# A change to a kernel

A Trainium2 kernel in raw Bass. Each change is traced through the code before it is run; then its result is given, and at the end why.

## The inputs

The reference program's inputs, by name, type and shape:

~~~text
x: float32 [4096, 128]
adj: int32 [4096, 4096]
L0_gnn_w_qkv: float32 [128, 384]
L0_gnn_w_proj: float32 [128, 128]
L0_gnn_b_proj: float32 [128]
L0_gnn_w1: float32 [128, 512]
L0_gnn_b1: float32 [512]
L0_gnn_w2: float32 [512, 128]
L0_gnn_b2: float32 [128]
L0_gnn_g1: float32 [128]
L0_gnn_be1: float32 [128]
L0_gnn_g2: float32 [128]
L0_gnn_be2: float32 [128]
L1_gnn_Wt: float32 [64, 128]
L1_gnn_bt: float32 [64]
L1_gnn_Wa: float32 [1, 64]
L1_gnn_ba: float32 [1]
L1_gnn_Wp: float32 [128, 64]
L1_gnn_bp: float32 [128]
L1_gnn_gamma: float32 [128]
L1_gnn_beta: float32 [128]
~~~

## The kernel

This version passes the check below. Parts that the changes do not touch are left out, as marked.

~~~python
from contextlib import ExitStack
import concourse.bass as bass
from concourse import mybir
F32 = mybir.dt.float32
BF16 = mybir.dt.bfloat16
I32 = mybir.dt.int32
ALU = mybir.AluOpType
ACT = mybir.ActivationFunctionType
AX = mybir.AxisListType
ds = bass.ds
P = 128
D = 128
H, HD = 8, 16
HG = H // 2
CH = 512
SUB = CH // P
VW = HD + 1
RT = 32
FF = 512
HID = 64
# ... lines 21 to 24 left out
EPS = 1e-5
SLOTS = 6
LEAD = 4
MRING = 8
MGROUP = 4
MAHEAD = 4
def gnn_kernel(nc, x, adj, adj_t, wq_rows, wk_rows, wv, w_proj, b_proj, w1, b1, w2, b2, g1, be1, g2, be2,
               Wt, wt_t, bt, Wa, ba, wp2, bp, gamma, beta, out):
    N = x.shape[0]
    NT, NC = N // P, N // CH
    TLS = 2 * NC * NT
# ... lines 36 to 38 left out
    m_dram = nc.dram_tensor("mask_t", (NC, P, NT, CH), BF16).ap()
    a_dram = nc.dram_tensor("attn_t", (NC, P, 2, CH), F32).ap()
    shift_dram = nc.dram_tensor("shift_t", (3 * H, N), BF16).ap()
    with ExitStack() as ctx:
        def sb(name, shape, dt):
            return ctx.enter_context(nc.sbuf_tensor(name, shape, dt))
        def sem(name):
            return ctx.enter_context(nc.semaphore(name))
# ... lines 47 to 50 left out
        m01 = sb("m01", [P, MRING, CH], BF16)
        acc_sb = sb("acc_sb", [P, 2, CH], F32)
        tail_words = sb("tail_words", [P, 3840], F32)
        q_shift = sb("q_shift", [P, 2, N], BF16)
# ... lines 55 to 61 left out
        cols = sb("cols", [P, 16], F32)
        small = sb("small", [P, 8, 16], F32)
        flag = sb("flag", [P, 2], I32)
        ps = ctx.enter_context(nc.psum_tensor("ps", [P, 8, CH], F32))
        k_pack = kq[:, 0:4 * N].rearrange("p (g i n) -> p g i n", g=2, i=2)
        q_pack = kq[:, 4 * N:10 * N].rearrange("p (g i n) -> p g i n", g=2, i=3)
        edges = kq[:, :].rearrange("p (s t q) -> p s t q", s=5, t=NT // 2)
        bank16 = [ps[:, b, :].bitcast(BF16) for b in range(8)]
        pool_words = probs[:, :, :, :].rearrange("p a b c -> p (a b c)")
# ... lines 71 to 119 left out
        scored = sem("scored")
        premasked = sem("premasked")
        opened = sem("opened")
# ... lines 123 to 125 left out
        acc_copied = [sem("acc_copied0"), sem("acc_copied1")]
        acc_stored = sem("acc_stored")
        def taker(*areas):
            at = [0, 0]
            def take(*shape):
                n = 1
                for s in shape:
                    n *= s
                if at[1] + n > areas[at[0]].shape[1]:
                    at[0], at[1] = at[0] + 1, 0
                    assert at[0] < len(areas)
                words = areas[at[0]]
                at[1] += n
                assert at[1] <= words.shape[1]
                v = words[:, at[1] - n:at[1]]
                return v.rearrange("p (a b) -> p a b", b=shape[-1]) if len(shape) > 1 else v
# ... lines 142 to 149 stand in the diff
        bproj_r, b2_r, bp_r, gamma_r, beta_r = lb(D), lb(D), lb(D), lb(D), lb(D)
        bt_r, wa_r, ba_r = lb(HID + 1), lb(HID), lb(1)
# ... lines 152 to 168 stand in the diff
        NM = FF // P
        HALF = NT // 2
        ERING = 5
        B_FF, B_OUT, B_ACC, B_TURN, B_HID, B_PROJ = 0, 2, 3, 5, 6, 7
        tail_in = sem("tail_in")
        acc_in = [sem("acc_in0"), sem("acc_in1")]
        wa_made, wa_copied, bt_step = sem("wa_made"), sem("wa_copied"), sem("bt_step")
# ... lines 176 to 178 left out
        projected = sem("projected")
# ... lines 180 to 185 stand in the diff
        hid_done, hid_made, hsum_made = sem("hid_done"), sem("hid_made"), sem("hsum_made")
        h_hi_made, h_rest_made, h_mid_made, h_lo_made = (sem("h_hi_made"), sem("h_rest_made"), sem("h_mid_made"),
                                                         sem("h_lo_made"))
        hsum_zeroed = sem("hsum_zeroed")
        edges_in = [sem(f"edges_in{u}") for u in range(ERING)]
        edges_used = sem("edges_used")
# ... lines 192 to 205 stand in the diff
                sp.wait_ge(xb_made, c - 1)
# ... lines 207 to 218 stand in the diff
                             (wa_c[0:HID, :], Wa.rearrange("a b -> b a"))):
                sp.dma_start(dst, src).then_inc(tail_in, 16)
            for r, v in ((bproj_r, b_proj), (b2_r, b2), (bp_r, bp), (gamma_r, gamma), (beta_r, beta),
                         (bt_r[:, 0:HID], bt), (wa_r, Wa.rearrange("a b -> (a b)")), (ba_r, ba)):
                sp.dma_start(r, v.rearrange("(a n) -> a n", a=1).to_broadcast([P, v.shape[0]])).then_inc(tail_in, 16)
# ... lines 224 to 227 left out
                sp.dma_start(dst, src.rearrange("(p a) -> p a", a=1)).then_inc(tail_in, 16)
# ... lines 229 to 266 stand in the diff
                pool.wait_ge(x2_made, c + 1)
                nc.gpsimd.tensor_tensor(x2_sb[:, c * SUB:(c + 1) * SUB, :], x2, per_row(bp_r), ALU.add)\
                    .then_inc(x2b_made, 1)
            def hidden_sum(c):
                pool.wait_ge(hid_made, c + 1)
                if c == 0:
                    pool.wait_ge(hsum_zeroed, 1)
                else:
# ... lines 275 to 283 stand in the diff
                x2_bias(i)
                if i + 1 < NC:
                    x1_bias(i + 1)
                if i + 2 < NC:
                    input_bias(i + 2)
                if i >= 1:
# ... lines 290 to 311 stand in the diff
                    act.wait_ge(projected, c)
                nc.scalar.activation(attT, ps[:, B_TURN, :], ACT.Copy).then_inc(attT_made, 1)
# ... lines 314 to 325 left out
            def turned_x2(c):
# ... lines 327 to 329 left out
                nc.scalar.activation(x2T, ps[:, B_HID, :], ACT.Copy).then_inc(x2T_made, 1)
            def hidden_high(c):
                act.wait_ge(hid_made, c + 1)
                nc.scalar.activation(h3[:, c * SUB:(c + 1) * SUB, 0:HID], hid[:, :, 0:HID], ACT.Copy)\
                    .then_inc(h_hi_made, 1)
            def hidden_middle(c):
                act.wait_ge(h_rest_made, c + 1)
# ... lines 337 to 342 stand in the diff
                gelu(i, 1)
# ... lines 344 to 358 left out
            hidden_middle(NC - 1)
# ... lines 360 to 385 stand in the diff
            dve.wait_ge(bt_step, 1)
            nc.vector.tensor_reduce(bt_r[:, HID:HID + 1], small[:, 0:4, :], AX.XY, ALU.add).then_inc(bt_step, 1)
            dve.wait_ge(bt_step, 2)
            nc.vector.tensor_tensor(bt_r[:, HID:HID + 1], bt_r[:, HID:HID + 1], ba_r, ALU.add).then_inc(bt_step, 1)
            def normalise_att(c):
# ... lines 391 to 395 left out
                nc.vector.reciprocal(rl.rearrange("p (a h) -> p a h", h=HG),
                                     t[:, :, :, :, HD].rearrange("p g s h -> p (g s) h")).then_inc(rl_made, 1)
# ... lines 398 to 407 left out
            def first_sum(c):
                dve.wait_ge(projected, c + 1)
                dve.wait_ge(xb_made, c + 1)
# ... lines 411 to 427 stand in the diff
                    dve.wait_ge(h2_turned, c)
                for s in range(SUB):
                    last = nc.vector.tensor_scalar(h2[:, s, :], x1[:, s, :], mv2[:, s, 0:1],
                                                   rstd2[:, s:s + 1], ALU.subtract, ALU.mult)
                last.then_inc(h2_made, 1)
            def second_sum(c):
# ... lines 434 to 438 left out
                nc.vector.tensor_tensor(x2, by_tile(B_OUT), x1b, ALU.add).then_inc(x2_made, 1)
# ... lines 440 to 447 left out
            def hidden_parts(c):
                at = slice(c * SUB, (c + 1) * SUB)
# ... lines 450 to 455 left out
            def hidden_low(c):
                at = slice(c * SUB, (c + 1) * SUB)
                dve.wait_ge(h_mid_made, c + 1)
# ... lines 459 to 467 stand in the diff
                if i + 1 < NC:
                    first_sum(i + 1)
                    normalise_x1(i + 1)
# ... lines 471 to 483 left out
            nc.vector.tensor_tensor(e1, s_row, mx, ALU.subtract)
            nc.vector.tensor_scalar(e0, mx, -1.0, NEG, ALU.mult, ALU.add).then_inc(row_step, 1)
# ... lines 486 to 502 stand in the diff
                                               op0=ALU.mult, op1=ALU.add).then_inc(den_step, 1)
                dve.wait_ge(den_step, 4 * j + 2)
                nc.vector.reciprocal(den, den).then_inc(den_step, 1)
                dve.wait_ge(den_step, 4 * j + 3)
# ... lines 507 to 552 stand in the diff
                                                   acc[c % 2][:, g, s * P:(s + 1) * P], identf[:, :])
                last.then_inc(acc_turned, 1)
            def turn_att(c):
# ... lines 556 to 558 left out
                for s in range(SUB):
                    last = nc.tensor.transpose(ps[:, B_TURN, s * P:(s + 1) * P],
                                               att[:, s * H:(s + 1) * H, :].rearrange("p h d -> p (h d)"),
                                               identf[:, :])
                last.then_inc(att_turned, 1)
            def project(c):
# ... lines 565 to 572 stand in the diff
                pe.wait_ge(h2_made, c + 1)
# ... lines 574 to 577 left out
            def turn_x2(c):
                pe.wait_ge(x2_made, c + 1)
                if c >= 1:
                    pe.wait_ge(hid_made, c)
                else:
                    pe.wait_ge(wa_copied, 1)
                for s in range(SUB):
                    last = nc.tensor.transpose(ps[:, B_HID, s * P:(s + 1) * P], x2[:, s, :], identf[:, :])
                last.then_inc(x2_turned, 1)
# ... lines 587 to 603 left out
            def hidden(c):
                pe.wait_ge(x2T_made, c + 1)
                for s in range(SUB):
# ... lines 607 to 615 stand in the diff
                ff1(i, (0, 1))
# ... lines 617 to 626 left out
                if i + 1 < NC:
# ... lines 628 to 652 stand in the diff
                pe.wait_ge(x2_made, NC)
                for s in range(SUB):
# ... lines 655 to 694 stand in the diff
        def gm_part(n):
            gm_used[0] += n
            return pool_words[:, gm_used[0] - n:gm_used[0]]
# ... lines 698 to 790 left out
        def phase_end(eng, n):
            eng.drain().then_inc(phase, 1)
            eng.wait_ge(phase, 5 * n)
# ... lines 794 to 798 left out
        def _(sp):
# ... lines 800 to 804 left out
            def store_mask(G):
                sp.wait_ge(mask_made, MGROUP * (G + 1))
                c, t, at = G * MGROUP // NT, G * MGROUP % NT, (G % 2) * MGROUP
                sp.dma_start(m_dram[c, :, t:t + MGROUP, :], m01[:, at:at + MGROUP, :])\
                    .then_inc(mask_stored[G % 2], 16)
            def store_acc(c):
                for g in range(2):
                    sp.wait_ge(acc_copied[g], c + 1)
                    sp.dma_start(a_dram[c, :, g, :], acc_sb[:, g, :]).then_inc(acc_stored, 16)
# ... lines 814 to 818 left out
            for k, v in enumerate((g1, be1)):
                sp.dma_start(cols[:, k:k + 1], v.rearrange("(p a) -> p a", a=1)).then_inc(params_in, 16)
# ... lines 821 to 828 left out
            for G in range(GROUPS):
                store_mask(G)
                if G + 2 < GROUPS:
# ... lines 832 to 844 stand in the diff
            nc.gpsimd.memset(ident[:, :], 0.0)
# ... lines 846 to 853 left out
            nc.gpsimd.memset(cols[:, 9:10], EPS).then_inc(ident_zeroed, 1)
# ... lines 855 to 859 left out
            def root(j):
                at = slice(j * SUB, j * SUB + SUB)
                pool.wait_ge(var_made, j + 1)
                nc.gpsimd.tensor_scalar(rstd[:, at], mv[:, at, 1], EPS, None, ALU.add).then_inc(eps_added, 1)
# ... lines 864 to 866 left out
            def squares(j):
                at = slice(j * CH, j * CH + CH)
# ... lines 869 to 874 left out
            def low_part(j):
                at = slice(j * CH, j * CH + CH)
# ... lines 877 to 879 left out
            def make_mask(X):
                G = X // MGROUP
# ... lines 882 to 901 left out
            def post_mask(k):
                pr = probs[:, k % SLOTS, 0, 0:CH]
                pool.wait_ge(opened, k + 1)
                pool.wait_ge(mask_made, k // 2 + 1)
                nc.gpsimd.tensor_tensor(pr, pr, m01[:, (k // 2) % MRING, :], ALU.mult).then_inc(postmasked, 1)
            for k in range(TLS):
# ... lines 908 to 914 stand in the diff
            act.wait_ge(params_in, 80)
            def norm_turned(j):
# ... lines 917 to 919 left out
                nc.scalar.activation(hT[:, j % 2, :], ps[:, j % 2, :], ACT.Identity, bias=cols[:, 1:2],
                                     scale=cols[:, 0:1]).then_inc(hT_made, 1)
            def high_parts(j):
                at = slice(j * CH, j * CH + CH)
                for i in range(4):
# ... lines 925 to 929 left out
                    nc.scalar.activation(hi, ps[:, 2 + i, :], ACT.Copy).then_inc(hi_made, 1)
            def middle_parts(j):
                at = slice(j * CH, j * CH + CH)
# ... lines 933 to 950 left out
            def exp_direct(k):
                act.wait_ge(scored, k + 1)
                if k >= SLOTS:
                    act.wait_ge(pv_done, k - SLOTS + 1)
                nc.scalar.activation(probs[:, k % SLOTS, 0, 0:CH], ps[:, bank(k, 0), :], ACT.Exp, scale=UNIT)\
                    .then_inc(opened, 1)
            def exp_rest(k):
                pr = probs[:, k % SLOTS, :, :].rearrange("p a n -> p (a n)")[:, CH:HG * CH]
                act.wait_ge(premasked, 2 * k + 2)
                nc.scalar.activation(pr, pr, ACT.Exp, scale=UNIT).then_inc(exped, 1)
            for k in range(TLS + 1):
                if k < TLS:
# ... lines 963 to 969 stand in the diff
            def statistics(j):
# ... lines 971 to 987 left out
            def rests(j):
                at = slice(j * CH, j * CH + CH)
# ... lines 990 to 998 left out
            def low_parts(j):
                at = slice(j * CH, j * CH + CH)
# ... lines 1001 to 1045 left out
            def pre_mask(k, hh, n):
                b = bank(k, hh)
                dve.wait_ge(scored, k + 1)
# ... lines 1049 to 1053 left out
                nc.vector.scalar_tensor_tensor(out=pr, in0=m.to_broadcast([P, n, CH]), scalar=1.0,
                                               in1=ps[:, b:b + n, :], op0=ALU.subtract, op1=ALU.add)\
                    .then_inc(premasked, 1)
            def copy_acc(c, g):
                dve.wait_ge(pv_done, 2 * NT * (c + 1) - 1 + g)
                if c > 0:
                    dve.wait_ge(acc_stored, 32 * c)
                nc.vector.tensor_copy(acc_sb[:, g, :], ps[:, 6 + g, :]).then_inc(acc_copied[g], 1)
            for k in range(TLS):
                pre_mask(k, 1, 1)
                done = k - LEAD - 1 - 2 * NT + 2
# ... lines 1065 to 1074 stand in the diff
            def turn_x(j):
                pe.wait_ge(xn_made, j + 1)
# ... lines 1077 to 1095 left out
            def sum_squares(j):
                for i in range(4):
                    pe.wait_ge(sq_made, 4 * j + i + 1)
                    for s in range(SUB):
                        at = i * NT + j * SUB + s
# ... lines 1101 to 1123 left out
            def scores(k, shifted):
                c, t, g = k // (2 * NT), k % (2 * NT) // 2, k % 2
                keys, queries = slice(t * P, (t + 1) * P), slice(c * CH, (c + 1) * CH)
                if shifted:
                    pe.wait_ge(mask_made, k // 2 + 1)
                if k > 0:
                    pe.wait_ge(opened, k)
                    pe.wait_ge(premasked, 2 * k - 1)
                if shifted:
                    for hh in range(HG):
                        nc.tensor.matmul(ps[:, bank(k, hh), :], big_i[:, :], m01[:, (k // 2) % MRING, :],
                                         start=True, stop=False)
                        nc.tensor.matmul(ps[:, bank(k, hh), :], ones_b[rows(hh), :], low_big[rows(hh), :],
                                         start=False, stop=False)
                    for hh in range(HG):
                        nc.tensor.matmul(ps[:, bank(k, hh), :], ones_b[rows(hh), :], q_shift[rows(hh), g, queries],
                                         start=False, stop=False)
                for i in range(3):
                    for hh in range(HG):
                        last = nc.tensor.matmul(ps[:, bank(k, hh), :], k_pack[rows(hh), g, i % 2, keys],
                                                q_pack[rows(hh), g, i, queries],
                                                start=i == 0 and not shifted, stop=i == 2)
                last.then_inc(scored, 1)
            def products(k):
                c, t, g = k // (2 * NT), k % (2 * NT) // 2, k % 2
                if t == 0 and c > 0:
                    pe.wait_ge(acc_copied[g], c)
                pe.wait_ge(exped, k + 1)
                pe.wait_ge(postmasked, k + 1)
                for hh in range(HG):
                    h = g * HG + hh
                    last = nc.tensor.matmul(ps[RT * hh:RT * hh + VW, 6 + g, :],
                                            v_sb[:, t, h * VW:(h + 1) * VW],
                                            probs[:, k % SLOTS, hh // 2, (hh % 2) * CH:(hh % 2 + 1) * CH],
# ... lines 1158 to 1166 stand in the diff
            too_large = pe.value_load(flag[0:1, 0:1], min_val=0, max_val=1)
            with pe.If(too_large > 0):
# ... lines 1169 to 1176 stand in the diff
def kernel(**inputs):
# ... lines 1178 to 1184 left out
    for at, name in enumerate(("wq_rows", "wk_rows")):
# ... lines 1186 to 1198 left out
~~~

## The check

Each version is built for the chip and then run in the instruction-level simulator with its race detector on. The run must end, and the outputs must be finite and agree with the reference within bounds. A version can fail by a data race, a semaphore race, a deadlock, NaN or inf, wrong values, a read of memory that it has not written, or a refusal by the build. The simulator fills memory that was never written with NaN and refuses most reads of bytes that still belong to an earlier tile. The race detector takes semaphore waits and drains, with what follows from them, as order. Queue order serves between TensorE's matmuls and transposes, except in the row-tile case below; on another engine it does not order a compute instruction's write after an earlier compute instruction's read, whatever the distance. It also counts as data races, when nothing orders them, two engines on one PSUM bank and 32-partition quadrant, reads included; two matmuls from different row tiles of one tiling mode into one bank and quadrant; and two Pool instructions in which different Q7 cores both read or both write the same 16 partitions, the cores being counted from each operand's start partition. A wait on an engine's compute instruction covers its earlier compute instructions. Most reads of SBUF or PSUM bytes last written under another tensor's name are refused, padding included.

## Change 1, to the kernel above

~~~diff
--- before.py
+++ after.py
@@ -142,8 +142,9 @@
             return take
         v_words = v_sb[:, :, :].rearrange("p t k -> p (t k)")
         adj_words = adj_in[:, :, :, :].rearrange("p a t q -> p (a t q)").bitcast(F32)
-        m_words = m01[:, :, :].rearrange("p s q -> p (s q)").bitcast(F32)
-        wb = taker(pool_words, v_words, adj_words, m_words)
+        q_words = q_shift[:, :, :].rearrange("p g n -> p (g n)").bitcast(F32)
+        eb = taker(adj_words, q_words)
+        wb = taker(pool_words, v_words)
         lb = taker(tail_words)
         w1_sb, w2_sb, wp_sb, wp2_sb = lb(FF), lb(FF // P, D), lb(D), lb(D)
         wt_aug, wt_raw, wa_c = lb(HID + 2), lb(D), lb(1)
@@ -152,17 +153,17 @@
         b1_c, g2_c, be2_c = lb(FF // P), lb(1), lb(1)
         x2_sb = wb(NT, D)
         h3 = wb(NT * 96).bitcast(BF16).rearrange("p (t k) -> p t k", k=3 * HID)
-        acc, xr, xb = [lb(2, CH), wb(2, CH)], [lb(SUB, D), wb(SUB, D)], [wb(SUB, D), wb(SUB, D)]
-        att, attT, x1 = wb(SUB * H, HD), wb(CH), wb(SUB, D)
-        ff = wb(FF // P, CH)
-        h2, h2T, x2 = wb(SUB, D), wb(CH), wb(SUB, D)
-        x1b, x2T = wb(SUB, D), wb(CH)
-        hid, rest_h, hsum = wb(SUB, HID + 1), wb(SUB, HID), wb(SUB, HID)
+        acc, xr, xb = [lb(2, CH), eb(2, CH)], [lb(SUB, D), eb(SUB, D)], [eb(SUB, D), eb(SUB, D)]
+        att, attT, x1 = eb(SUB * H, HD), eb(CH), eb(SUB, D)
+        x1b, h2, h2T = eb(SUB, D), eb(SUB, D), eb(CH)
+        ff, hsum, onesf = eb(FF // P, CH), eb(SUB, HID), eb(P)
+        bn2, mv2, rl, rstd2 = eb(SUB, 6), eb(SUB, 2), eb(2 * SUB * HG), eb(SUB)
+        x2, x2T = wb(SUB, D), wb(CH)
+        hid, rest_h = wb(SUB, HID + 1), wb(SUB, HID)
         s_row, e1, e0, mx = wb(NT), wb(NT), wb(NT), wb(NT)
         b_sb, deg_sb, s_sb = wb(CH), wb(CH), wb(CH)
         x2c, y, y_out = wb(SUB, D), wb(SUB, D), wb(SUB, D)
-        csT, csum_w, onesf = wb(P), wb(D), wb(P)
-        bn2, mv2, rl, rstd2 = wb(SUB, 6), wb(SUB, 2), wb(2 * SUB * HG), wb(SUB)
+        csT, csum_w = wb(P), wb(D)
         ybn, ymv, yrs = wb(SUB, 6), wb(SUB, 2), wb(SUB)
         den, aw, ew = wb(SUB), wb(SUB), wb(SUB)
         BANK_A, BANK_B, BANK_D = (0, 3), (1, 4), (5, 7)
@@ -180,6 +181,7 @@
         xb_made = sem("xb_made")
         x1_made, bn2_made, mv2_made = sem("x1_made"), sem("bn2_made"), sem("mv2_made")
         eps2_added, rstd2_made, x1b_made = sem("eps2_added"), sem("rstd2_made"), sem("x1b_made")
+        warmed = sem("warmed")
         h2_made, h2_turned, h2T_made = sem("h2_made"), sem("h2_turned"), sem("h2T_made")
         ff1_done, gelu_made, ff2_done = sem("ff1_done"), sem("gelu_made"), sem("ff2_done")
         x2_made, x2b_made, x2_turned, x2T_made = sem("x2_made"), sem("x2b_made"), sem("x2_turned"), sem("x2T_made")
@@ -192,14 +194,21 @@
         row_step, e_made = sem("row_step"), sem("e_made")
         cs_done, cs_copied, csw_done, csw_made = sem("cs_done"), sem("cs_copied"), sem("csw_done"), sem("csw_made")
         b_copied, deg_copied, s_made = sem("b_copied"), sem("deg_copied"), sem("s_made")
+        deg_summed, low_summed, deg_done = sem("deg_summed"), sem("low_summed"), sem("deg_done")
         y_done = sem("y_done")
-        den_step, x2c_made, y_step, yr_step, y_normed = (sem("den_step"), sem("x2c_made"), sem("y_step"),
-                                                         sem("yr_step"), sem("y_normed"))
-        scaled, out_made, out_stored = sem("scaled"), sem("out_made"), sem("out_stored")
+        den_step, x2c_made, y_step, scaled = sem("den_step"), sem("x2c_made"), sem("y_step"), sem("scaled")
+        yr_added, yr_made = sem("yr_added"), sem("yr_made")
+        out_made, out_stored = sem("out_made"), sem("out_stored")
+        turns = [0, 2, 1] + list(range(3, 2 * NC))
         def per_row(v, n=D):
             return v.rearrange("p (a d) -> p a d", a=1).to_broadcast([P, SUB, n])
         def by_tile(b, n=D):
             return ps[:, b, 0:SUB * n].rearrange("p (s d) -> p s d", s=SUB)
+        def y_bank(s):
+            b, at = (B_OUT, s * D) if s < 2 else (B_HID, P + (s - 2) * D)
+            return ps[:, b, at:at + D]
+        def proj_bank(c):
+            return B_PROJ if c > 0 else B_FF + 1
         def load_sums(sp, c):
             if c >= 2:
                 sp.wait_ge(acc_turned, c - 1)
@@ -207,12 +216,12 @@
             sp.dma_start(acc[c % 2][:, :, :], a_dram[c, :, :, :]).then_inc(acc_in[c % 2], 16)
             sp.dma_start(xr[c % 2][:, :, :], x[c * CH:(c + 1) * CH, :].rearrange("(s p) d -> p s d", p=P))\
                 .then_inc(acc_in[c % 2], 16)
-        def load_edges(sp, n):
-            if n >= ERING:
-                sp.wait_ge(edges_used, n - ERING + 1)
-            j, half = n // 2, n % 2
-            sp.dma_start(edges[:, n % ERING, :, :], m_dram[j, :, half * HALF:(half + 1) * HALF, :])\
-                .then_inc(edges_in[n % ERING], 16)
+        def load_edges(sp, i):
+            if i >= ERING:
+                sp.wait_ge(edges_used, i - ERING + 1)
+            j, half = turns[i] // 2, turns[i] % 2
+            sp.dma_start(edges[:, i % ERING, :, :], m_dram[j, :, half * HALF:(half + 1) * HALF, :])\
+                .then_inc(edges_in[i % ERING], 16)
         def tail_parameters(sp):
             for dst, src in ((w1_sb, w1), (w2_sb[:, :, :], w2.rearrange("(m p) d -> p m d", p=P)),
                              (wp_sb, w_proj), (wp2_sb, wp2), (wt_aug[:, 0:HID], wt_t), (wt_raw[0:HID, :], Wt),
@@ -229,38 +238,40 @@
         N_TAIL_IN = 16 * (17 + NM)
         def tail_sync(sp):
             load_sums(sp, 1)
+            sp.wait_ge(scored, TLS)
             load_edges(sp, 0)
+            for g in range(2):
+                sp.wait_ge(acc_copied[g], NC)
+                sp.dma_start(a_dram[NC - 1, :, g, :], acc_sb[:, g, :]).then_inc(acc_stored, 16)
             load_sums(sp, 2)
             load_edges(sp, 1)
             for n in range(2, ERING):
                 load_sums(sp, n + 1)
                 load_edges(sp, n)
             for c in range(ERING + 1, NC):
+                if c == NC - 1:
+                    sp.wait_ge(acc_stored, 32 * NC)
                 load_sums(sp, c)
             for n in range(ERING, 2 * NC):
                 load_edges(sp, n)
-            sp.wait_ge(out_stored, 16 * NC)
+            sp.wait_ge(out_stored, 32 * NC)
         def tail_gpsimd(pool):
             pool.wait_ge(tail_in, N_TAIL_IN)
-            nc.gpsimd.memset(onesf, 1.0)
-            nc.gpsimd.memset(hsum, 0.0).then_inc(hsum_zeroed, 1)
+            pool.wait_ge(scored, TLS)
             def input_bias(c):
                 pool.wait_ge(acc_in[c % 2], 32 * (c // 2) + 32)
                 if c >= 2:
                     pool.wait_ge(x1_made, c - 1)
                 nc.gpsimd.tensor_tensor(xb[c % 2], xr[c % 2], per_row(bproj_r), ALU.add).then_inc(xb_made, 1)
             def root(c):
-                pool.wait_ge(mv2_made, c + 1)
-                if c >= 1:
-                    pool.wait_ge(h2_made, c)
-                nc.gpsimd.tensor_tensor(rstd2, mv2[:, :, 1], cols[:, 9:10].to_broadcast([P, SUB]), ALU.add)\
-                    .then_inc(eps2_added, 1)
                 pool.wait_ge(eps2_added, c + 1)
                 nc.gpsimd.tensor_tensor(rstd2, rstd2, cols[:, 8:9].to_broadcast([P, SUB]), ALU.pow)\
                     .then_inc(rstd2_made, 1)
             def x1_bias(c):
                 pool.wait_ge(x1_made, c + 1)
-                if c >= 1:
+                if c == 0:
+                    pool.wait_ge(h2_made, 1)
+                else:
                     pool.wait_ge(x2_made, c)
                 nc.gpsimd.tensor_tensor(x1b, x1, per_row(b2_r), ALU.add).then_inc(x1b_made, 1)
             def x2_bias(c):
@@ -275,9 +286,11 @@
                     pool.wait_ge(hsum_made, c)
                 nc.gpsimd.tensor_tensor(hsum, hsum, hid[:, :, 0:HID], ALU.add).then_inc(hsum_made, 1)
             input_bias(0)
+            nc.gpsimd.memset(onesf, 1.0)
+            nc.gpsimd.memset(hsum, 0.0).then_inc(hsum_zeroed, 1)
+            input_bias(1)
             root(0)
             x1_bias(0)
-            input_bias(1)
             for i in range(NC):
                 if i + 1 < NC:
                     root(i + 1)
@@ -290,22 +303,14 @@
                     hidden_sum(i - 1)
             hidden_sum(NC - 1)
             for j in range(NC):
-                pool.wait_ge(y_step, 3 * j + 3)
-                nc.gpsimd.tensor_tensor(yrs, ymv[:, :, 1], cols[:, 9:10].to_broadcast([P, SUB]), ALU.add)\
-                    .then_inc(yr_step, 1)
-                pool.wait_ge(yr_step, 2 * j + 1)
-                nc.gpsimd.tensor_tensor(yrs, yrs, cols[:, 8:9].to_broadcast([P, SUB]), ALU.pow)\
-                    .then_inc(yr_step, 1)
-                pool.wait_ge(y_normed, j + 1)
-                if j > 0:
-                    pool.wait_ge(out_stored, 16 * j)
-                nc.gpsimd.tensor_tensor(y_out, y, per_row(gamma_r), ALU.mult).then_inc(scaled, 1)
-                pool.wait_ge(scaled, j + 1)
-                nc.gpsimd.tensor_tensor(y_out, y_out, per_row(beta_r), ALU.add).then_inc(out_made, 1)
+                for u in range(2):
+                    at = slice(2 * u, 2 * u + 2)
+                    pool.wait_ge(yr_added, 2 * j + u + 1)
+                    nc.gpsimd.tensor_tensor(yrs[:, at], yrs[:, at], cols[:, 8:9].to_broadcast([P, 2]), ALU.pow)\
+                        .then_inc(yr_made, 1)
         def tail_scalar(act):
             act.wait_ge(tail_in, N_TAIL_IN)
-            act.wait_ge(wa_made, 1)
-            nc.scalar.activation(wt_aug[:, HID:HID + 1], ps[:, B_HID, 0:1], ACT.Copy).then_inc(wa_copied, 1)
+            nc.scalar.activation(small[:, 7, 0:1], cols[:, 9:10], ACT.Gelu_apprx_tanh).then_inc(warmed, 1)
             def turned_att(c):
                 act.wait_ge(att_turned, c + 1)
                 if c >= 1:
@@ -337,6 +342,8 @@
                 nc.scalar.activation(h3[:, c * SUB:(c + 1) * SUB, HID:2 * HID], rest_h, ACT.Copy)\
                     .then_inc(h_mid_made, 1)
             turned_att(0)
+            act.wait_ge(wa_made, 1)
+            nc.scalar.activation(wt_aug[:, HID:HID + 1], ps[:, B_HID, 0:1], ACT.Copy).then_inc(wa_copied, 1)
             turned_h2(0)
             for i in range(NC):
                 gelu(i, 0)
@@ -360,26 +367,34 @@
             act.wait_ge(row_step, 2)
             nc.scalar.activation(e1, e1, ACT.Exp)
             nc.scalar.activation(e0, e0, ACT.Exp).then_inc(e_made, 1)
-            act.wait_ge(cs_done, 1)
-            nc.scalar.activation(csT[0:HID, :], ps[0:HID, B_OUT, 0:P], ACT.Copy).then_inc(cs_copied, 1)
-            act.wait_ge(csw_done, 1)
-            nc.scalar.activation(csum_w, ps[:, B_OUT, P:2 * P], ACT.Copy).then_inc(csw_made, 1)
+            def neighbours(j):
+                act.wait_ge(deg_summed, j + 1)
+                if j > 0:
+                    act.wait_ge(deg_done, j)
+                nc.scalar.activation(deg_sb, ps[:, BANK_D[j % 2], :], ACT.Copy).then_inc(deg_copied, 1)
+            def low_sums(j):
+                act.wait_ge(low_summed, j + 1)
+                if j > 0:
+                    act.wait_ge(s_made, 2 * j)
+                nc.scalar.activation(b_sb, ps[:, BANK_B[j % 2], :], ACT.Copy).then_inc(b_copied, 1)
             def store(j):
-                act.wait_ge(out_made, j + 1)
-                act.dma_start(out[j * CH:(j + 1) * CH, :].rearrange("(s p) d -> p s d", p=P), y_out)\
-                    .then_inc(out_stored, 16)
+                for u in range(2):
+                    at = j * CH + u * CH // 2
+                    act.wait_ge(out_made, 2 * j + u + 1)
+                    act.dma_start(out[at:at + CH // 2, :].rearrange("(s p) d -> p s d", p=P),
+                                  y_out[:, 2 * u:2 * u + 2, :]).then_inc(out_stored, 16)
             for j in range(NC):
-                act.wait_ge(edges_used, 2 * j + 2)
-                if j > 0:
-                    act.wait_ge(s_made, j)
-                nc.scalar.activation(b_sb, ps[:, BANK_B[j % 2], :], ACT.Copy).then_inc(b_copied, 1)
-                if j > 0:
-                    act.wait_ge(y_done, j)
-                nc.scalar.activation(deg_sb, ps[:, BANK_D[j % 2], :], ACT.Copy).then_inc(deg_copied, 1)
-                if j > 0:
+                neighbours(j)
+                low_sums(j)
+                if j == 0:
+                    act.wait_ge(cs_done, 1)
+                    nc.scalar.activation(csT[0:HID, :], ps[0:HID, B_OUT, 0:P], ACT.Copy).then_inc(cs_copied, 1)
+                    act.wait_ge(csw_done, 1)
+                    nc.scalar.activation(csum_w, ps[:, B_OUT, P:2 * P], ACT.Copy).then_inc(csw_made, 1)
+                else:
                     store(j - 1)
             store(NC - 1)
-        def tail_vector(dve):
+        def tail_vector(dve, copy_acc):
             dve.wait_ge(tail_in, N_TAIL_IN)
             nc.vector.tensor_tensor(small[:, 0:4, :].rearrange("p a b -> p (a b)"), bt_r[:, 0:HID], wa_r, ALU.mult)\
                 .then_inc(bt_step, 1)
@@ -411,17 +426,19 @@
                 if c >= 1:
                     dve.wait_ge(x1b_made, c)
                     dve.wait_ge(h2_made, c)
-                nc.vector.tensor_tensor(x1, by_tile(B_PROJ), xb[c % 2], ALU.add).then_inc(x1_made, 1)
+                nc.vector.tensor_tensor(x1, by_tile(proj_bank(c)), xb[c % 2], ALU.add).then_inc(x1_made, 1)
                 dve.wait_ge(x1_made, c + 1)
                 for s in range(SUB):
                     last = nc.vector.bn_stats(bn2[:, s, :], x1[:, s, :])
                 last.then_inc(bn2_made, 1)
                 dve.wait_ge(bn2_made, c + 1)
-                if c >= 1:
-                    dve.wait_ge(rstd2_made, c)
                 for s in range(SUB):
                     last = nc.vector.bn_aggr(mv2[:, s, :], bn2[:, s, :])
                 last.then_inc(mv2_made, 1)
+                dve.wait_ge(mv2_made, c + 1)
+                if c >= 1:
+                    dve.wait_ge(h2_made, c)
+                nc.vector.tensor_scalar(rstd2, mv2[:, :, 1], EPS, None, ALU.add).then_inc(eps2_added, 1)
             def normalise_x1(c):
                 dve.wait_ge(rstd2_made, c + 1)
                 if c >= 1:
@@ -459,9 +476,11 @@
                 nc.vector.tensor_tensor(h3[:, at, 2 * HID:3 * HID], rest_h, h3[:, at, HID:2 * HID],
                                         ALU.subtract).then_inc(h_lo_made, 1)
             normalise_att(0)
+            for g in range(2):
+                copy_acc(NC - 1, g)
             first_sum(0)
+            normalise_x1(0)
             normalise_att(1)
-            normalise_x1(0)
             for i in range(NC):
                 if i >= 2:
                     hidden_low(i - 2)
@@ -486,17 +505,20 @@
             dve.wait_ge(e_made, 1)
             nc.vector.tensor_tensor(e1, e1, e0, ALU.subtract).then_inc(row_step, 1)
             dve.wait_ge(row_step, 3)
-            dve.wait_ge(csw_made, 1)
             def add_parts(j):
-                dve.wait_ge(b_copied, j + 1)
-                if j > 0:
-                    dve.wait_ge(y_done, j)
-                nc.vector.tensor_tensor(s_sb, ps[:, BANK_A[j % 2], :], b_sb, ALU.add).then_inc(s_made, 1)
+                for u in range(2):
+                    at = slice(u * CH // 2, (u + 1) * CH // 2)
+                    dve.wait_ge(b_copied, j + 1)
+                    dve.wait_ge(edges_used, turns.index(2 * j + 1) + 1)
+                    if j > 0:
+                        dve.wait_ge(y_done, 2 * j - 1 + u)
+                    nc.vector.tensor_tensor(s_sb[:, at], ps[:, BANK_A[j % 2], at], b_sb[:, at], ALU.add)\
+                        .then_inc(s_made, 1)
             def weights(j):
                 at = slice(j * SUB, (j + 1) * SUB)
-                dve.wait_ge(y_done, j + 1)
+                dve.wait_ge(deg_done, j + 1)
                 if j > 0:
-                    dve.wait_ge(y_step, 3 * j)
+                    dve.wait_ge(y_step, 6 * j)
                 nc.vector.tensor_tensor(den, ps[:, B_HID, 0:SUB], e1[:, at], ALU.mult).then_inc(den_step, 1)
                 dve.wait_ge(den_step, 4 * j + 1)
                 nc.vector.scalar_tensor_tensor(out=den, in0=e0[:, at], scalar=float(N), in1=den,
@@ -507,46 +529,61 @@
                 nc.vector.tensor_tensor(ew, e0[:, at], den, ALU.mult)
                 nc.vector.tensor_tensor(aw, e1[:, at], den, ALU.mult).then_inc(den_step, 1)
                 dve.wait_ge(den_step, 4 * j + 4)
+                if j == 0:
+                    dve.wait_ge(csw_made, 1)
                 for s in range(SUB):
                     last = nc.vector.scalar_tensor_tensor(out=x2c[:, s, :], in0=csum_w, scalar=ew[:, s:s + 1],
                                                           in1=x2_sb[:, j * SUB + s, :], op0=ALU.mult, op1=ALU.add)
                 last.then_inc(x2c_made, 1)
-            def residual(j):
+            def residual(j, u):
                 dve.wait_ge(x2c_made, j + 1)
+                dve.wait_ge(y_done, 2 * j + u + 1)
                 if j > 0:
-                    dve.wait_ge(scaled, j)
-                for s in range(SUB):
-                    last = nc.vector.scalar_tensor_tensor(out=y[:, s, :], in0=ps[:, B_OUT, s * D:(s + 1) * D],
+                    dve.wait_ge(out_made, 2 * j - 1 + u)
+                for s in range(2 * u, 2 * u + 2):
+                    last = nc.vector.scalar_tensor_tensor(out=y[:, s, :], in0=y_bank(s),
                                                           scalar=aw[:, s:s + 1], in1=x2c[:, s, :],
                                                           op0=ALU.mult, op1=ALU.add)
                 last.then_inc(y_step, 1)
-                dve.wait_ge(y_step, 3 * j + 1)
-                for s in range(SUB):
+                dve.wait_ge(y_step, 6 * j + 3 * u + 1)
+                for s in range(2 * u, 2 * u + 2):
                     last = nc.vector.bn_stats(ybn[:, s, :], y[:, s, :])
                 last.then_inc(y_step, 1)
-                dve.wait_ge(y_step, 3 * j + 2)
-                for s in range(SUB):
+                dve.wait_ge(y_step, 6 * j + 3 * u + 2)
+                for s in range(2 * u, 2 * u + 2):
                     last = nc.vector.bn_aggr(ymv[:, s, :], ybn[:, s, :])
                 last.then_inc(y_step, 1)
-            def finish(j):
-                dve.wait_ge(yr_step, 2 * j + 2)
-                for s in range(SUB):
-                    last = nc.vector.tensor_scalar(y[:, s, :], y[:, s, :], ymv[:, s, 0:1], yrs[:, s:s + 1],
-                                                   ALU.subtract, ALU.mult)
-                last.then_inc(y_normed, 1)
+            def finish(j, u):
+                dve.wait_ge(y_step, 6 * j + 3 * u + 3)
+                at = slice(2 * u, 2 * u + 2)
+                nc.vector.tensor_scalar(yrs[:, at], ymv[:, at, 1], EPS, None, ALU.add).then_inc(yr_added, 1)
+                for s in range(2 * u, 2 * u + 2):
+                    last = nc.vector.scalar_tensor_tensor(out=y[:, s, :], in0=y[:, s, :], scalar=ymv[:, s, 0:1],
+                                                          in1=gamma_r, op0=ALU.subtract, op1=ALU.mult)
+                last.then_inc(scaled, 1)
+                dve.wait_ge(scaled, 2 * j + u + 1)
+                dve.wait_ge(yr_made, 2 * j + u + 1)
+                if j > 0:
+                    dve.wait_ge(out_stored, 32 * j)
+                for s in range(2 * u, 2 * u + 2):
+                    last = nc.vector.scalar_tensor_tensor(out=y_out[:, s, :], in0=y[:, s, :], scalar=yrs[:, s:s + 1],
+                                                          in1=beta_r, op0=ALU.mult, op1=ALU.add)
+                last.then_inc(out_made, 1)
             for j in range(NC):
+                weights(j)
                 add_parts(j)
-                weights(j)
-                residual(j)
-                finish(j)
-        def tail_tensor(pe):
+                for u in range(2):
+                    residual(j, u)
+                    finish(j, u)
+        def tail_tensor(pe, products):
             pe.wait_ge(tail_in, N_TAIL_IN)
-            nc.tensor.matmul(ps[:, B_HID, 0:1], wt_raw[0:HID, :], wa_c[0:HID, :], start=True, stop=True)\
-                .then_inc(wa_made, 1)
             def turn_acc(c):
                 pe.wait_ge(acc_in[c % 2], 32 * (c // 2) + 32)
                 if c >= 1:
                     pe.wait_ge(att_made, c)
+                else:
+                    pe.wait_ge(opened, TLS)
+                    pe.wait_ge(premasked, 2 * TLS)
                 for g in range(2):
                     for s in range(SUB):
                         last = nc.tensor.transpose(ps[:, B_ACC + g, s * P:(s + 1) * P],
@@ -565,8 +602,10 @@
                 pe.wait_ge(attT_made, c + 1)
                 if c >= 1:
                     pe.wait_ge(x1_made, c)
-                for s in range(SUB):
-                    last = nc.tensor.matmul(ps[:, B_PROJ, s * D:(s + 1) * D], attT[:, s * P:(s + 1) * P],
+                if c == 1:
+                    pe.wait_ge(acc_copied[1], NC)
+                for s in range(SUB):
+                    last = nc.tensor.matmul(ps[:, proj_bank(c), s * D:(s + 1) * D], attT[:, s * P:(s + 1) * P],
                                             wp_sb, start=True, stop=True)
                 last.then_inc(projected, 1)
             def turn_h2(c):
@@ -607,9 +646,16 @@
                     last = nc.tensor.matmul(ps[:, B_HID, s * (HID + 1):(s + 1) * (HID + 1)],
                                             x2T[:, s * P:(s + 1) * P], wt_aug[:, 0:HID + 1], start=True, stop=True)
                 last.then_inc(hid_done, 1)
+            products(TLS - 4)
             turn_acc(0)
+            products(TLS - 3)
+            products(TLS - 2)
             turn_att(0)
+            products(TLS - 1)
             project(0)
+            pe.wait_ge(acc_copied[0], NC)
+            nc.tensor.matmul(ps[:, B_HID, 0:1], wt_raw[0:HID, :], wa_c[0:HID, :], start=True, stop=True)\
+                .then_inc(wa_made, 1)
             turn_acc(1)
             turn_h2(0)
             for i in range(NC):
@@ -628,25 +674,37 @@
                     turn_h2(i + 1)
                 if i >= 1:
                     hidden(i - 1)
-            def sums_high(n):
+            def degrees(i):
+                n = turns[i]
                 j, half = n // 2, n % 2
-                pe.wait_ge(edges_in[n % ERING], 16 * (n // ERING + 1))
+                pe.wait_ge(edges_in[i % ERING], 16 * (i // ERING + 1))
                 if half == 0 and j >= 2:
-                    pe.wait_ge(s_made, j - 1)
                     pe.wait_ge(deg_copied, j - 1)
-                for t in range(half * HALF, (half + 1) * HALF):
-                    nc.tensor.matmul(ps[:, BANK_A[j % 2], :], h3[:, t, 0:2 * HID], edges[:, n % ERING, t % HALF, :],
-                                     start=t == 0, stop=t == NT - 1)
-            def sums_low(n):
-                j, half = n // 2, n % 2
-                for t in range(half * HALF, (half + 1) * HALF):
-                    r = (t % 2) * HID
-                    nc.tensor.matmul(ps[r:r + HID, BANK_B[j % 2], :], h3[:, t, 2 * HID:3 * HID],
-                                     edges[:, n % ERING, t % HALF, :], start=t < 2, stop=t >= NT - 2)
                 for t in range(half * HALF, (half + 1) * HALF):
                     r = (t % 4) * RT
                     last = nc.tensor.matmul(ps[r:r + RT, BANK_D[j % 2], :], one_col[:, :],
-                                            edges[:, n % ERING, t % HALF, :], start=t < 4, stop=t >= NT - 4)
+                                            edges[:, i % ERING, t % HALF, :], start=t < 4, stop=t >= NT - 4)
+                if half == 1:
+                    last.then_inc(deg_summed, 1)
+            def sums_low(i):
+                n = turns[i]
+                j, half = n // 2, n % 2
+                if half == 0 and j >= 2:
+                    pe.wait_ge(b_copied, j - 1)
+                for t in range(half * HALF, (half + 1) * HALF):
+                    r = (t % 2) * HID
+                    last = nc.tensor.matmul(ps[r:r + HID, BANK_B[j % 2], :], h3[:, t, 2 * HID:3 * HID],
+                                            edges[:, i % ERING, t % HALF, :], start=t < 2, stop=t >= NT - 2)
+                if half == 1:
+                    last.then_inc(low_summed, 1)
+            def sums_high(i):
+                n = turns[i]
+                j, half = n // 2, n % 2
+                if half == 0 and j >= 2:
+                    pe.wait_ge(s_made, 2 * j - 2)
+                for t in range(half * HALF, (half + 1) * HALF):
+                    last = nc.tensor.matmul(ps[:, BANK_A[j % 2], :], h3[:, t, 0:2 * HID],
+                                            edges[:, i % ERING, t % HALF, :], start=t == 0, stop=t == NT - 1)
                 last.then_inc(edges_used, 1)
             def column_sums():
                 pe.wait_ge(hsum_made, NC)
@@ -655,40 +713,63 @@
                     last = nc.tensor.matmul(ps[0:HID, B_OUT, 0:P], hsum[:, s, :], onesf,
                                             start=s == 0, stop=s == SUB - 1)
                 last.then_inc(cs_done, 1)
+            def project_columns():
                 pe.wait_ge(cs_copied, 1)
                 nc.tensor.matmul(ps[:, B_OUT, P:2 * P], csT[0:HID, :], wp2_sb[0:HID, :], start=True, stop=True)\
                     .then_inc(csw_done, 1)
+            def project_degrees(j):
+                pe.wait_ge(deg_copied, j + 1)
+                if j > 0:
+                    pe.wait_ge(y_step, 6 * j - 2)
+                for s in range(SUB):
+                    last = nc.tensor.matmul(ps[:, B_HID, s:s + 1], deg_sb[:, s * P:(s + 1) * P], onesf[:, 0:1],
+                                            start=True, stop=True)
+                last.then_inc(deg_done, 1)
             def project_sums(j):
-                pe.wait_ge(s_made, j + 1)
-                pe.wait_ge(deg_copied, j + 1)
-                if j == 0:
-                    pe.wait_ge(csw_made, 1)
-                else:
-                    pe.wait_ge(y_step, 3 * j - 2)
-                    pe.wait_ge(den_step, 4 * j)
-                for s in range(SUB):
-                    nc.tensor.matmul(ps[:, B_HID, s:s + 1], deg_sb[:, s * P:(s + 1) * P], onesf[:, 0:1],
-                                     start=True, stop=True)
-                for s in range(SUB):
-                    last = nc.tensor.matmul(ps[:, B_OUT, s * D:(s + 1) * D], s_sb[:, s * P:(s + 1) * P], wp2_sb,
-                                            start=True, stop=True)
-                last.then_inc(y_done, 1)
+                for u in range(2):
+                    pe.wait_ge(s_made, 2 * j + u + 1)
+                    if u == 1:
+                        pe.wait_ge(den_step, 4 * j + 1)
+                    elif j == 0:
+                        pe.wait_ge(csw_made, 1)
+                    else:
+                        pe.wait_ge(y_step, 6 * j - 5)
+                    for s in range(2 * u, 2 * u + 2):
+                        last = nc.tensor.matmul(y_bank(s), s_sb[:, s * P:(s + 1) * P], wp2_sb,
+                                                start=True, stop=True)
+                    last.then_inc(y_done, 1)
             pe.wait_ge(h_lo_made, NC // 2)
             pe.wait_ge(gelu_made, NM * NC)
+            pe.wait_ge(x1_made, NC)
+            degrees(0)
+            sums_low(0)
+            turn_x2(NC - 1)
             sums_high(0)
-            turn_x2(NC - 1)
-            sums_low(0)
             hidden(NC - 1)
+            degrees(1)
+            sums_low(1)
+            sums_high(1)
             pe.wait_ge(h_lo_made, NC)
-            sums_high(1)
-            sums_low(1)
+            degrees(2)
+            sums_low(2)
             column_sums()
-            for j in range(1, NC):
-                sums_high(2 * j)
+            project_degrees(0)
+            sums_high(2)
+            project_columns()
+            degrees(3)
+            sums_low(3)
+            project_sums(0)
+            project_degrees(1)
+            sums_high(3)
+            for j in range(2, NC):
+                degrees(2 * j)
                 sums_low(2 * j)
                 project_sums(j - 1)
+                sums_high(2 * j)
+                degrees(2 * j + 1)
+                sums_low(2 * j + 1)
+                project_degrees(j)
                 sums_high(2 * j + 1)
-                sums_low(2 * j + 1)
             project_sums(NC - 1)
         block = ctx.enter_context(nc.Block())
         gm_used = [0]
@@ -832,13 +913,11 @@
                     load_adj(G + 2)
                 if G >= per_chunk and G % per_chunk == 1:
                     store_acc(G // per_chunk - 1)
-            load_sums(sp, 0)
-            store_acc(NC - 1)
-            sp.wait_ge(acc_stored, 32 * NC)
             for u in range(2):
                 sp.wait_ge(mask_stored[u], 16 * (GROUPS // 2))
                 sp.wait_ge(adj_loaded[u], 16 * (GROUPS // 2))
-            phase_end(sp, 2)
+            sp.wait_ge(acc_stored, 32 * (NC - 1))
+            load_sums(sp, 0)
             tail_sync(sp)
         @block.gpsimd
         def _(pool):
@@ -908,7 +987,6 @@
                 if k % 2 == 0 and k // 2 + MAHEAD < TILES:
                     make_mask(k // 2 + MAHEAD)
                 post_mask(k)
-            phase_end(pool, 2)
             tail_gpsimd(pool)
         @block.scalar
         def _(act):
@@ -963,7 +1041,6 @@
                     exp_direct(k)
                 if k > 0:
                     exp_rest(k - 1)
-            phase_end(act, 2)
             tail_scalar(act)
         @block.vector
         def _(dve):
@@ -1065,10 +1142,7 @@
                 if done >= 0 and done % (2 * NT) < 2:
                     copy_acc(done // (2 * NT), done % (2 * NT))
                 pre_mask(k, 2, 2)
-            for g in range(2):
-                copy_acc(NC - 1, g)
-            phase_end(dve, 2)
-            tail_vector(dve)
+            tail_vector(dve, copy_acc)
         @block.tensor
         def _(pe):
             pe.wait_ge(const_made, 1)
@@ -1158,9 +1232,8 @@
                                             start=t == 0, stop=t == NT - 1)
                 last.then_inc(pv_done, 1)
             def attention(shifted):
-                for k in range(TLS + LEAD):
-                    if k < TLS:
-                        scores(k, shifted)
+                for k in range(TLS):
+                    scores(k, shifted)
                     if k >= LEAD:
                         products(k - LEAD)
             clear()
@@ -1169,8 +1242,7 @@
                 attention(True)
             with pe.Else():
                 attention(False)
-            phase_end(pe, 2)
-            tail_tensor(pe)
+            tail_tensor(pe, products)
 _INS = ["x", "adj", "adj_t", "wq_rows", "wk_rows", "wv", "L0_gnn_w_proj", "L0_gnn_b_proj", "L0_gnn_w1", "L0_gnn_b1",
         "L0_gnn_w2", "L0_gnn_b2", "L0_gnn_g1", "L0_gnn_be1", "L0_gnn_g2", "L0_gnn_be2", "L1_gnn_Wt", "wt_t",
         "L1_gnn_bt", "L1_gnn_Wa", "L1_gnn_ba", "wp2", "L1_gnn_bp", "L1_gnn_gamma", "L1_gnn_beta"]
~~~

### Trace

1. Hunks in order.
- Takers: `eb` over `adj_words` and `q_words`, `wb` over `pool_words` and `v_words`; `m01` is no longer reused.
- Buffers: `acc[1]`, `xr[1]`, `xb`, `att`, `attT`, `x1`, `x1b`, `h2`, `h2T`, `ff`, `hsum`, `onesf`, `bn2`, `mv2`, `rl`, `rstd2` move to `eb`.
- Semaphores: `warmed`, `deg_summed`, `low_summed`, `deg_done`, `yr_added`, `yr_made` added; `yr_step`, `y_normed` removed. `turns`, `y_bank`, `proj_bank` added.
- SP: `load_edges` by `turns`; the last accumulator store moves into the tail.
- Pool: `root` keeps only the power; memsets move; the end loop keeps only powers.
- ACT: Gelu warm-up, `wa_copied` later, `neighbours`, `low_sums`, half stores.
- DVE: eps adds, last `copy_acc` in the tail, halved `add_parts`, `residual`, `finish`.
- PE: last four `products` in the tail, project 0 in bank 1, split sums.
- `phase_end(…, 2)` removed on all five engines.

2. Sizes. Five edge slots of NT/2 tiles equal 10*N for any N. The order `ERING+1` to NC suits NC=8, so N=4096, NT=32, TLS=512. `eb` needs 1024+3*512+3*512 = 4096 words up to `x1`, then 3*512+2048+256+128+24+8+32+4 = 4036. `q_shift` holds 2*4096 bf16 = 4096 words, so the second part fits. The allocation of `adj_in` is omitted; 2 by 4 by 512 4-byte words would be exactly 4096. `wb` needs 12212 words, and six `probs` slots of 2048 words give 12288 if `probs` is fp32. These allocations grow nothing in SBUF.

3. Can a tail write land on live `adj_in`? SP waits `mask_stored[u]` and `adj_loaded[u]` in full before `load_sums(sp, 0)` and `load_sums(sp, 1)`. The final `store_mask` waited for `mask_made` 256, so the mask reads are over. Pool writes `xb[0]` only after `acc_in[0]` reaches 32, which comes behind those SP waits, so the Pool write-after-read has a semaphore path. DVE's `att` and ACT's `attT` follow `acc_turned`, which follows `acc_in[0]`. Closed.

4. Can `q_words` be overwritten while the scores read `q_shift`? Pool has `pool.wait_ge(scored, TLS)` before `onesf` and `hsum`. DVE writes `rl` after `acc_turned`, a PE increment behind all scores. `ff`, `h2` and `x1b` come later still. `load_edges(sp, 0)` over `kq` also has `sp.wait_ge(scored, TLS)`. The load of `q_shift` and its waits are omitted.

5. Can `wb` overwrite `probs` before products 508 to 511 finish (slots 4, 5, 0, 1)? The first `wb` writes are `x2` and what follows it. They need `ff2`, which PE issues after `products(TLS - 1)` and `project(0)`. That closes it, and `v_sb` likewise.

6. Score banks 0 to 5. `turn_acc(0)` waits `opened` 512 and `premasked` 1024; each k gives two premasked increments (1,1 and 2,2). All score-bank reads are then done, so banks 3, 4, 5 and 1 are free. Bank 1 for project 0 is read by `first_sum(0)`; `ff1(0)` needs h2T, which follows `h2_made`, which follows that read. Bank 6 for `wa_made` waits `acc_copied[0]` NC, and bank 7 for project 1 waits `acc_copied[1]` NC.

7. Last copy. In the DVE loop `done = k - 67`; chunk 6 is copied at k = 451 and 452, chunk 7 would be 515, outside the loop. The tail copies wait `pv_done` 511 (product 510, bank 6 complete) and 512 (bank 7). The needed `acc_stored` 224 comes from `store_acc(6)` at G=57. Is there a cycle? PE issues product 508, `turn_acc(0)`, 509 and 510, then `turn_att(0)`, which needs `att_made` 1, which DVE gives before the copies. Product 511 then lets the copies pass. SP stores chunk 7 before `load_sums(2)`, and `c == NC - 1` waits 256. No cycle.

8. `root` and `first_sum`. `eps2_added` is given by DVE after `mv2_made` c+1. For c≥1 the `h2_made` c wait covers older DVE reads of `mv2` and `rstd2`. `bn2` is rewritten after the earlier `mv2_made` wait. Pool's `x1_bias(0)` waits `h2_made` 1, while `normalise_x1(0)` needs only `rstd2_made` 1, issued earlier by `root(0)`. No deadlock. `normalise_att(1)` after it needs `acc_turned` 2, from a PE instruction that waits only `att_made` 1 and loads.

9. Warm-up writes `small[:, 7, 0:1]`; DVE's printed tail accesses are `small[:, 0:4, :]`. Any other use of row 7 would lie in omitted lines. Its input `cols[:, 9:10]` is set by `memset` long before; legal for ScalarE.

10. Edge order. `turns` is 0,2,1,3,4,… and slot `i % 5` is reused after `edges_used` i-4, incremented by `sums_high(i)` in order 0,1,2,3,…, the last reader of each slot. Load 5 waits 1, and its `edges_in[0]` wait is 32. Right.

11. Accumulation. i=0 opens banks 0,1,5; i=1 opens 3,4,7; i=2 (n=1) continues the first set. By the Trainium skill's PSUM rules a `first_mm` clears only its bank and quadrants, so the sets do not meet. Within bank 1, t=0 and t=1 start separate 64-partition halves; in bank 5, t=0..3 start separate quadrants. Before this, `gelu_made` all frees 0, 1 and 5, and the new `x1_made` NC frees 3, 4, 7. i=0 and i=1 use tiles 0..15, that is chunks 0..3, covered by `h_lo_made` NC//2; i=2 waits NC.

12. Reuse of sum banks at j=2: `deg_copied` 1, `b_copied` 1, `s_made` 2 (both halves of j=0). At j=7: 6, 6, 12. All match. `add_parts(0)` waits `edges_used` 3, since `turns.index(1)` is 2; j=1 waits 4. SBUF reuse: `deg_sb` on `deg_done` j, `b_sb` on `s_made` 2j, `s_sb` half u on `y_done` 2j-1+u.

13. Banks 2 and 6 at the end. `column_sums` waits `hsum_made` NC, so hid is out of bank 6. `project_sums` u=1 writes columns 128..383 of bank 6: is DVE still reading degrees in columns 0..3? `den_step` 4j+1 closes that. `project_degrees(j)` waits `y_step` 6j-2, the first step of `residual(j-1, 1)`. u=0 in bank 2 waits `y_step` 6j-5. For j=0 it waits `csw_made`.

14. Cycle test. `weights(0)` needs `deg_done` 1 and `csw_made` 1; PE gives both before `project_sums(0)`. ACT runs `neighbours(0)`, `low_sums(0)`, then csT, each fed earlier by PE. `project_degrees(1)` needs `y_step` 4, hence `finish(0, 0)`, whose `yr_made` 1 Pool supplies alone. `project_sums(1)` needs `s_made` 3, after `edges_used` 4 from `sums_high(3)`, and `den_step` 5, after `deg_done` 2 from `project_degrees(1)`; PE issues both before it. `project_degrees(2)` needs `y_step` 10, past `finish(1, 0)` and its `out_stored` 32; ACT issued `store(0)` before `neighbours(2)`. The pattern repeats to j=7.

15. `finish`. `yrs` half u is rewritten after `residual(j, u)` waited `out_made` 2j-1+u, covering the old reads of `yrs`, `ymv`, `y`. The in-place y waits `y_step` 6j+3u+3. The result is (y-mean)*gamma*rstd+beta, as before. Each `residual` operation has one PSUM tensor input. Stores total 2*8*16 = 256 = `32 * NC`.

16. No printed line shows a fault. The riskiest access is the tail's takeover of `adj_in`, `q_shift` and the score banks with the barrier gone; `mask_stored`, `scored` TLS, `opened` TLS and `premasked` 2*TLS close it. Remaining doubt is in omitted lines (row 7 of `small`, the `q_shift` load). The forecast is a pass.

Verdict before the run: it passes the check (chance of passing: 85 in 100).

### Result

The version passed the check. It also gave the right result on a Trainium2 chip.

## Why change 1 passed

A near version failed with a data race:

~~~text
PsumBankConflict: PSUM bank conflict (core 0): DVE READ(ps) and the earlier PE WRITE(ps) both use PSUM bank 2, partitions 0-31, and nothing orders them: the earlier instruction is PE instruction #8996 and engine DVE is only synchronized with PE instructions through #8994.
Prior Instruction I-40545 :  PE Matmult out=[dt.float32@ps_set+1408:[[4096, 128], [1, 128]]] in=[dt.float32@tail_words_set+1152:[[3840, 128], [1, 128]], dt.float32@probs_set+10244:[[12288, 128], [1, 128]]] start_tensor_calc=True stop_tensor_calc=True tile_size=(128, 128) tile_position=(0, 0)  update:S[y_done]++1
[cut]
~~~

From that version to this one:

~~~diff
--- before.py
+++ after.py
@@ -205,4 +205,7 @@
         def by_tile(b, n=D):
             return ps[:, b, 0:SUB * n].rearrange("p (s d) -> p s d", s=SUB)
+        def y_bank(s):
+            b, at = (B_OUT, s * D) if s < 2 else (B_HID, P + (s - 2) * D)
+            return ps[:, b, at:at + D]
         def proj_bank(c):
             return B_PROJ if c > 0 else B_FF + 1
@@ -539,5 +542,5 @@
                     dve.wait_ge(out_made, 2 * j - 1 + u)
                 for s in range(2 * u, 2 * u + 2):
-                    last = nc.vector.scalar_tensor_tensor(out=y[:, s, :], in0=ps[:, B_OUT, s * D:(s + 1) * D],
+                    last = nc.vector.scalar_tensor_tensor(out=y[:, s, :], in0=y_bank(s),
                                                           scalar=aw[:, s:s + 1], in1=x2c[:, s, :],
                                                           op0=ALU.mult, op1=ALU.add)
@@ -718,5 +721,5 @@
                 pe.wait_ge(deg_copied, j + 1)
                 if j > 0:
-                    pe.wait_ge(den_step, 4 * j)
+                    pe.wait_ge(y_step, 6 * j - 2)
                 for s in range(SUB):
                     last = nc.tensor.matmul(ps[:, B_HID, s:s + 1], deg_sb[:, s * P:(s + 1) * P], onesf[:, 0:1],
@@ -726,10 +729,12 @@
                 for u in range(2):
                     pe.wait_ge(s_made, 2 * j + u + 1)
-                    if j == 0:
+                    if u == 1:
+                        pe.wait_ge(den_step, 4 * j + 1)
+                    elif j == 0:
                         pe.wait_ge(csw_made, 1)
                     else:
-                        pe.wait_ge(y_step, 6 * j - 5 + 3 * u)
+                        pe.wait_ge(y_step, 6 * j - 5)
                     for s in range(2 * u, 2 * u + 2):
-                        last = nc.tensor.matmul(ps[:, B_OUT, s * D:(s + 1) * D], s_sb[:, s * P:(s + 1) * P], wp2_sb,
+                        last = nc.tensor.matmul(y_bank(s), s_sb[:, s * P:(s + 1) * P], wp2_sb,
                                                 start=True, stop=True)
                     last.then_inc(y_done, 1)
~~~

It holds most narrowly in the halved `project_sums` and `residual`. DVE starts `residual(j, 0)` once `y_done` is 2j+1, while PE may still be issuing the u=1 matmuls. `y_bank` sends s=2 and s=3 to bank 6, columns 128 to 383, so DVE reads bank 2 while PE writes bank 6.

The near version wrote all four blocks to `ps[:, B_OUT, s * D:(s + 1) * D]`. The message's output `ps_set+1408` is bank 2, column 384, so s=3. Its operand `probs_set+10244` is the fourth block of `s_sb`. The DVE read is likely `residual(j, 0)`, synchronized only through #8994, likely the s=1 matmul; #8996 is two later. The columns differ, yet the bank and quadrant are the same.

That rule is in the message, the check's text and the Trainium skill's PSUM page, which measured it as a hardware error.

With the sharing of bank 6 come two different waits in place of the near version's. `pe.wait_ge(den_step, 4 * j + 1)` puts the u=1 writes behind the degree read and the previous tile's residual. `pe.wait_ge(y_step, 6 * j - 2)` puts the next degree write behind the read in `residual(j - 1, 1)`.

Before the change, one `y_done` followed all four matmuls, so no read overlapped them.

The trace in hindsight. The forecast was right. Step 13 decided it: it places the u=1 writes in columns 128 to 383 of bank 6 and checks `den_step` 4j+1, `y_step` 6j-2 and 6j-5. It never asks whether `residual(j, 0)` can read while the u=1 matmuls write, which is the pair the near version lost on. Step 16 ranks the takeover of the old buffers as riskiest instead.

One clause of step 14 is false: PE does not give `csw_made`. PE gives `csw_done` in `project_columns`, and ACT then gives `csw_made` with the copy to `csum_w`; both still precede what `project_sums(0)` needs, so the no-cycle conclusion stands. Step 2's doubt about `probs` is settled by the message's row of 12288 words, read as float32.

Steps 2, 4 and 9 rest partly on left-out lines: the size of `adj_in`, the load of `q_shift` and any other uses of row 7 of `small`. Step 6's score banks rest on the omitted `bank`. The pass shows no fault there.

To carry over. When one completion count over several matmuls is split so that a reader starts on the first half, check that the second half writes another PSUM bank, since disjoint columns of one bank and quadrant still conflict. Then check each other user of the bank that receives the moved half.
